# A change to a kernel

A Trainium2 kernel in Tile for eight cores. Each change is traced through the code before it is run; then its result is given, and at the end why.

## The inputs

From the reference program:

~~~python
kernel_name = 'mk_xattn_seq_d2_seqx_r4_f9a3ee'
~~~

The reference program's inputs, by name, type and shape, before any split over the cores:

~~~text
x: bfloat16 [128, 128, 256]
ctx_1024: bfloat16 [128, 128, 256]
mask_1x1xSxS2_fk1: bfloat16 [1, 1, 128, 128]
mask_Bx1x1xS2_fk0: bfloat16 [128, 1, 1, 128]
L0_xattn_mask: bfloat16 [256, 256]
L0_xattn_wq: bfloat16 [128, 16, 3]
L0_xattn_wk: bfloat16 [128, 16, 3]
L0_xattn_wv: bfloat16 [128, 16, 3]
L0_xattn_gamma: bfloat16 [128]
L0_xattn_beta: bfloat16 [128]
L1_xattn_mha1_wq: bfloat16 [256, 256]
L1_xattn_mha1_bq: bfloat16 [256]
L1_xattn_mha1_wk: bfloat16 [256, 256]
L1_xattn_mha1_bk: bfloat16 [256]
L1_xattn_mha1_wv: bfloat16 [256, 256]
L1_xattn_mha1_bv: bfloat16 [256]
L1_xattn_mha1_wo: bfloat16 [256, 256]
L1_xattn_mha1_bo: bfloat16 [256]
L1_xattn_mha2_wq: bfloat16 [256, 256]
L1_xattn_mha2_bq: bfloat16 [256]
L1_xattn_mha2_wk: bfloat16 [256, 256]
L1_xattn_mha2_bk: bfloat16 [256]
L1_xattn_mha2_wv: bfloat16 [256, 256]
L1_xattn_mha2_bv: bfloat16 [256]
L1_xattn_mha2_wo: bfloat16 [256, 256]
L1_xattn_mha2_bo: bfloat16 [256]
L1_xattn_ffn_w1: bfloat16 [256, 1024]
L1_xattn_ffn_b1: bfloat16 [1024]
L1_xattn_ffn_w2: bfloat16 [1024, 256]
L1_xattn_ffn_b2: bfloat16 [256]
L1_xattn_ln1_g: bfloat16 [256]
L1_xattn_ln1_b: bfloat16 [256]
L1_xattn_ln2_g: bfloat16 [256]
L1_xattn_ln2_b: bfloat16 [256]
L1_xattn_ln3_g: bfloat16 [256]
L1_xattn_ln3_b: bfloat16 [256]
~~~

## The kernel

This version passes the check below.

~~~python
from concourse import bass, mybir
from concourse.masks import make_identity
F32 = mybir.dt.float32
BF = mybir.dt.bfloat16
ACT = mybir.ActivationFunctionType
ALU = mybir.AluOpType
AX = mybir.AxisListType
NU = 8
LAG = 4
SHIFT2 = 30.0
SUM_LO, SUM_HI = 1e-30, 1e30
def input_shard_spec():
    ax = ("core_a", "core_b", "hbm")
    return {
        "x": (ax, None, None),
        "ctx_1024": (ax, None, None),
        "mask_Bx1x1xS2_fk0": (ax, None, None, None),
    }
class NS:
    pass
def bc(ap, n):
    return ap.unsqueeze(1).to_broadcast([128, n, ap.shape[1]])
def load_unit(tc, P, W, u, ins):
    nc = tc.nc
    ts = []
    for n, src in (("xp", "x"), ("cp", "ctx_1024")):
        t = P.io.tile([128, 2, 258], BF, name=n, bufs=2 if W.safe else {"xp": 4, "cp": 7}[n])
        nc.sync.dma_start(out=t[:, :, 1:257], in_=ins[src][bass.ds(2 * u, 2), :, :].rearrange("b c l -> c b l"))
        nc.gpsimd.tensor_copy(t[:, :, 0:258:257], t[:, :, 2:256:253])
        ts.append(t)
    return ts
def setup_a(tc, ins, P):
    nc = tc.nc
    W = NS()
    W.safe = False
    c = P.const
    m8 = c.tile([128, 8], F32, name="m8")
    nc.gpsimd.memset(m8[:], 1.0)
    nc.gpsimd.affine_select(out=m8[:], in_=m8[:], pattern=[[-16, 8]], compare_op=ALU.is_ge, fill=0.0, base=0, channel_multiplier=1)
    nc.gpsimd.affine_select(out=m8[:], in_=m8[:], pattern=[[16, 8]], compare_op=ALU.is_ge, fill=0.0, base=15, channel_multiplier=-1)
    W.ident = c.tile([128, 128], BF, name="ident")
    make_identity(nc, W.ident[:])
    wc = {}
    for n in ("wq", "wk", "wv"):
        wc[n] = c.tile([128, 16, 3], BF, name="w_c" + n)
        nc.scalar.dma_start(out=wc[n][:], in_=ins["L0_xattn_" + n][:, :, :])
    W.io0 = load_unit(tc, P, W, 0, ins)
    m0 = c.tile([128, 2, 256], BF, name="w_m0")
    nc.sync.dma_start(out=m0[:], in_=ins["L0_xattn_mask"][:, :].rearrange("(t p) k -> p t k", p=128))
    meo = c.tile([128, 2], F32, name="meo")
    W.me, W.mo = meo[:, 0:1], meo[:, 1:2]
    for n in ("wq", "wk", "wv"):
        wt = c.tile([128, 3, 128], BF, name="ct" + n)
        ps = P.ps.tile([128, 3, 128], BF, name="ps_w", tag="a")
        for t in range(3):
            ex = P.tmp.tile([128, 8, 16], BF, name="ex")
            nc.vector.tensor_tensor(out=ex[:], in0=bc(wc[n][:, :, t], 8), in1=m8[:].unsqueeze(2).to_broadcast([128, 8, 16]), op=ALU.mult)
            nc.tensor.transpose(ps[:, t, :], ex[:].rearrange("p g i -> p (g i)"), W.ident[:])
        nc.vector.tensor_copy(wt[:], ps[:])
        setattr(W, "c" + n, wt)
        if n == "wq":
            nc.vector.tensor_reduce(out=meo[:], in_=m8[:].rearrange("p (g e) -> p e g", e=2), axis=AX.X, op=ALU.add)
    e0 = c.tile([128, 2, 256], BF, name="e0")
    nc.scalar.activation(e0[:], m0[:], ACT.Exp, scale=-1e9)
    W.e0 = e0
    W.eps = {}
    for e in (1e-5, 1e-6):
        W.eps[e] = c.tile([128, 1], F32, name="eps%d" % len(W.eps))
        nc.vector.memset(W.eps[e][:], e)
    W.onec = c.tile([128, 1], BF, name="onec")
    nc.vector.memset(W.onec[:], 1.0)
    W.va0 = [c.tile([128, 4, 8, 17], BF, name="va0_%d" % i) for i in range(3)]
    W.va1 = [c.tile([128, 2, 16, 17], BF, name="va1_%d" % i) for i in range(3)]
    W.va2 = [c.tile([128, 2, 16, 17], BF, name="va2_%d" % i) for i in range(3)]
    for v in W.va0 + W.va1 + W.va2:
        nc.vector.memset(v[:, :, :, 16:17], 1.0)
    return W
def setup_b(tc, ins, P, W):
    nc = tc.nc
    c = P.const
    def load(name, shape, ap, eng):
        t = c.tile(shape, BF, name="w_" + name)
        eng.dma_start(out=t[:], in_=ap)
        return t
    W.g0 = load("g0", [128, 128], ins["L0_xattn_gamma"][:].unsqueeze(0).to_broadcast([128, 128]), nc.sync)
    W.b0 = load("b0", [128, 128], ins["L0_xattn_beta"][:].unsqueeze(0).to_broadcast([128, 128]), nc.sync)
    for n in ("wk", "wq", "wv", "wo"):
        setattr(W, "mha1" + n, load("mha1" + n, [128, 2, 256], ins["L1_xattn_mha1_" + n][:, :].rearrange("(t p) f -> p t f", p=128), nc.sync))
    rows = c.tile([28, 128], BF, name="vrows")
    names = ["mha1_bq", "mha1_bk", "mha1_bv", "mha2_bq", "mha2_bk", "mha2_bv", "ln1_g", "ln1_b", "ln2_g", "ln2_b"]
    r = 0
    W.col = {}
    for i, n in enumerate(names):
        nc.sync.dma_start(out=rows[r:r + 2, :], in_=ins["L1_xattn_" + n][:].rearrange("(t p) -> t p", p=128))
        W.col[n] = r
        r += 2
    nc.sync.dma_start(out=rows[r:r + 8, :], in_=ins["L1_xattn_ffn_b1"][:].rearrange("(t p) -> t p", p=128))
    W.col["ffn_b1"] = r
    mb = load("mb", [128, 128], ins["mask_1x1xSxS2_fk1"][0, 0, 0:1, :].to_broadcast([128, 128]), nc.sync)
    brow = c.tile([1, 3, 256], BF, name="brow")
    for i, n in enumerate(("mha1_bo", "mha2_bo", "ffn_b2")):
        nc.sync.dma_start(out=brow[:, i, :], in_=ins["L1_xattn_" + n][:].unsqueeze(0))
    m2 = load("m2", [16, 128], ins["mask_Bx1x1xS2_fk0"][:, 0, 0, :], nc.sync)
    for n in ("wk", "wq", "wv", "wo"):
        setattr(W, "mha2" + n, load("mha2" + n, [128, 2, 256], ins["L1_xattn_mha2_" + n][:, :].rearrange("(t p) f -> p t f", p=128), nc.sync))
    W.w1 = load("w1", [128, 2, 1024], ins["L1_xattn_ffn_w1"][:, :].rearrange("(t p) f -> p t f", p=128), nc.sync)
    W.w2 = load("w2", [128, 8, 256], ins["L1_xattn_ffn_w2"][:, :].rearrange("(t p) f -> p t f", p=128), nc.sync)
    W.g3 = load("g3", [128, 256], ins["L1_xattn_ln3_g"][:].unsqueeze(0).to_broadcast([128, 256]), nc.sync)
    W.b3 = load("b3", [128, 256], ins["L1_xattn_ln3_b"][:].unsqueeze(0).to_broadcast([128, 256]), nc.sync)
    ps = P.ps.tile([128, 28], BF, name="ps_v", tag="a")
    nc.tensor.transpose(ps[:], rows[:], W.ident[0:28, 0:28])
    W.cols = c.tile([128, 28], F32, name="cols")
    nc.vector.tensor_copy(W.cols[:], ps[:])
    colsb = c.tile([128, 28], BF, name="colsb")
    nc.vector.tensor_copy(colsb[:], W.cols[:])
    W.ones2 = c.tile([128, 128], BF, name="ones2")
    nc.vector.memset(W.ones2[:], 0.0)
    nc.vector.memset(W.ones2[0:1, :], 1.0)
    W.brows = c.tile([128, 3, 256], BF, name="brows")
    nc.vector.memset(W.brows[:], 0.0)
    for i, k in enumerate(("mha1", "mha2")):
        ps = P.ps.tile([1, 256], F32, name="ps_b", tag="a")
        cv = W.col[k + "_bv"]
        for t in range(2):
            nc.tensor.matmul(ps[:], colsb[:, cv + t:cv + t + 1], getattr(W, k + "wo")[:, t, :], start=(t == 0), stop=(t == 1))
        nc.vector.tensor_tensor(out=W.brows[0:1, i, :], in0=ps[:], in1=brow[:, i, :], op=ALU.add)
    nc.vector.tensor_copy(W.brows[0:1, 2, :], brow[:, 2, :])
    W.rg, W.rb = {}, {}
    for i, n in ((1, "ln1"), (2, "ln2")):
        W.rg[n] = load("rg" + n, [128, 256], ins["L1_xattn_%s_g" % n][:].unsqueeze(0).to_broadcast([128, 256]), nc.sync)
        t = load("rb" + n, [128, 256], ins["L1_xattn_%s_b" % n][:].unsqueeze(0).to_broadcast([128, 256]), nc.sync)
        ps = P.ps.tile([128, 256], F32, name="ps_r", tag="a")
        nc.tensor.matmul(ps[:], W.ones2[:], W.brows[:, i, :], start=True, stop=True)
        W.rb[n] = c.tile([128, 256], BF, name="rbb" + n)
        nc.vector.tensor_tensor(out=W.rb[n][:], in0=ps[:], in1=t[:], op=ALU.add)
    ps = P.ps.tile([128, 16], BF, name="ps_m2", tag="a")
    nc.tensor.transpose(ps[:], m2[:], W.ident[0:16, 0:16])
    W.m2c = c.tile([128, 16], F32, name="m2c")
    nc.vector.tensor_scalar(W.m2c[:], ps[:], -1e9, -SHIFT2, op0=ALU.mult, op1=ALU.add)
    W.mb = mb
    pieces = (-3992977408.0, -7012352.0, -10240.0)
    assert sum(pieces) == -4e9
    pid3 = c.tile([128, 4], F32, name="pid3")
    nc.gpsimd.iota(pid3[:], pattern=[[-32, 4]], base=0, channel_multiplier=1, allow_small_or_imprecise_dtypes=True)
    sel = c.tile([128, 3, 4], F32, name="sel")
    for i in range(3):
        nc.vector.tensor_scalar(sel[:, i, :], pid3[:], float(i), pieces[i], op0=ALU.is_equal, op1=ALU.mult)
    val = c.tile([128, 1], F32, name="val")
    nc.vector.tensor_reduce(out=val[:], in_=sel[:], axis=AX.XY, op=ALU.add)
    W.crow = c.tile([128, 512], BF, name="crow")
    nc.vector.memset(W.crow[:], 1.0)
    nc.vector.tensor_scalar(W.crow[:], W.crow[:], val[:], None, op0=ALU.mult)
    mm = c.tile([128, 1], F32, name="mm")
    nc.vector.tensor_reduce(out=mm[:], in_=mb[:], axis=AX.X, op=ALU.min)
    W.mmb = c.tile([128, 1], F32, name="mmb")
    nc.vector.tensor_scalar(W.mmb[:], mm[:], 1e9, None, op0=ALU.mult)
def rstd_of(nc, P, W, mv, n, eps):
    ln = P.st.tile([128, 4], F32, name="ln")
    nc.scalar.activation(ln[:, 0:n], mv[:, 0:n, 1], ACT.Ln, bias=W.eps[eps][:])
    rs = P.st.tile([128, 4], F32, name="rs")
    nc.scalar.activation(rs[:, 0:n], ln[:, 0:n], ACT.Exp, scale=-0.5)
    return rs
def masked_pair(nc, P, W, qf, shape, tag):
    qe = P.w.tile(shape, BF, name="qe" + tag)
    qo = P.w.tile(shape, BF, name="qo" + tag)
    nc.vector.tensor_scalar(qe[:], qf[:], W.me, None, op0=ALU.mult)
    nc.gpsimd.tensor_scalar(qo[:], qf[:], W.mo, 1.0, op0=ALU.mult, op1=ALU.mult)
    return qe, qo
def rc_of(P, W, u, o):
    if W.safe:
        return P.st.tile([128, 16], F32, name="src")[:]
    return P.rc[:, 96 * u + o:96 * u + o + 16]
def causal(nc, p, n):
    nc.gpsimd.affine_select(out=p, in_=p, pattern=[[0, n], [1, 128]], compare_op=ALU.is_ge, fill=0.0, base=0, channel_multiplier=-1)
def layer0(tc, P, W, u, ins):
    nc = tc.nc
    xp, cp = W.io0 if u is P.u0 else load_unit(tc, P, W, u, ins)
    psq = P.ps.tile([128, 2, 256], F32, name="psq", tag="a")
    for t in range(3):
        nc.tensor.matmul(psq[:], W.cwq[:, t, :], xp[:, :, t:t + 256], start=(t == 0), stop=(t == 2))
    qf = P.w.tile([128, 2, 256], BF, name="qf0")
    nc.scalar.copy(qf[:], psq[:])
    qe, qo = masked_pair(nc, P, W, qf, [128, 2, 256], "0")
    yield
    psk = P.ps.tile([128, 2, 256], F32, name="psk", tag="a")
    for t in range(3):
        nc.tensor.matmul(psk[:], W.cwk[:, t, :], cp[:, :, t:t + 256], start=(t == 0), stop=(t == 2))
    kf = P.w.tile([128, 2, 256], BF, name="kf0")
    nc.vector.tensor_copy(kf[:], psk[:])
    yield
    psv = P.ps.tile([128, 4, 128], F32, name="psv", tag="a")
    for b in range(2):
        for kt in range(2):
            for t in range(3):
                nc.tensor.matmul(psv[:, b * 2 + kt, :], cp[:, b, kt * 128 + t:kt * 128 + t + 128], W.cwv[:, t, :], start=(t == 0), stop=(t == 2))
    va = W.va0[0 if W.safe else u % 3]
    nc.scalar.copy(va[:, :, :, 0:16], psv[:].rearrange("p k (h d) -> p k h d", d=16))
    yield
    pt0, pt1 = {}, {}
    sc = float(8.0 ** -0.5)
    def scores0(b):
        ss = [P.ps2.tile([128, 2, 512], F32, name="s2", tag="s") for _ in range(2)]
        for e, q in ((0, qe), (1, qo)):
            for g in range(4):
                r = 32 * g
                nc.tensor.matmul(ss[g // 2][:, g % 2, e * 256:(e + 1) * 256], kf[r:r + 32, b, 0:128], q[r:r + 32, b, :], start=True, stop=True)
        for half in range(2):
            p = P.pt.tile([128, 4, 256], BF, name="pt0")
            nc.scalar.activation(p[:].rearrange("p (g e) q -> p g (e q)", g=2), ss[half][:], ACT.Exp, scale=sc)
            causal(nc, p[:, :, 0:128], 4)
            pt0[b, half] = p
    def scores1():
        ss = [P.ps2.tile([128, 2, 512], F32, name="s2", tag="s") for _ in range(2)]
        for b in range(2):
            for e, q in ((0, qe), (1, qo)):
                for g in range(4):
                    r = 32 * g
                    o = (b * 2 + e) * 128
                    nc.tensor.matmul(ss[g // 2][:, g % 2, o:o + 128], kf[r:r + 32, b, 128:256], q[r:r + 32, b, 128:256], start=True, stop=True)
        for half in range(2):
            p = P.pt.tile([128, 8, 128], BF, name="pt1")
            nc.scalar.activation(p[:].rearrange("p (g e) q -> p g (e q)", g=2), ss[half][:], ACT.Exp, scale=sc)
            causal(nc, p[:], 8)
            pt1[half] = p
    if not W.safe:
        scores1()
        yield
        yield
        scores0(0)
        yield
        yield
        scores0(1)
        yield
        yield
    xr = P.w.tile([128, 4, 128], F32, name="xr")
    mv = P.st.tile([128, 4, 2], F32, name="mv")
    bs = P.st.tile([128, 4, 6], F32, name="bs")
    for b in range(2):
        po = P.ps.tile([128, 16, 17], F32, name="po", tag="a")
        for qt in range(2):
            for h in range(8):
                if W.safe:
                    r, q = 32 * (h // 2), (qe, qo)[h % 2]
                    pT = safe_head(nc, P, W, q[r:r + 32, b, qt * 128:(qt + 1) * 128], kf[r:r + 32, b, :], W.M0[:, qt, :], sc)
                    for kt in range(2):
                        nc.tensor.matmul(po[:, qt * 8 + h, :], pT[:, kt, :], va[:, b * 2 + kt, h, :], start=(kt == 0), stop=(kt == 1))
                    continue
                half, ge = h // 4, h % 4
                o, m = qt * 8 + h, min(3, 8 - h)
                nc.tensor.matmul(po[:, o:o + m, :], pt0[b, half][:, ge, qt * 128:(qt + 1) * 128], va[:, b * 2, h:h + m, :], start=True, stop=(qt == 0))
                if qt == 1:
                    nc.tensor.matmul(po[:, o:o + m, :], pt1[half][:, (ge // 2) * 4 + b * 2 + ge % 2, :], va[:, b * 2 + 1, h:h + m, :], start=False, stop=True)
        psx = P.ps.tile([128, 2, 128], BF, name="psx", tag="a")
        for qt in range(2):
            nc.tensor.transpose(psx[:, qt, :], xp[:, b, 1 + qt * 128:129 + qt * 128], W.ident[:])
        rc = rc_of(P, W, u, 16 * b)
        nc.vector.reciprocal(rc, po[:, :, 16])
        on = P.w.tile([128, 16, 16], F32, name="on0")
        nc.vector.tensor_tensor(out=on[:], in0=po[:, :, 0:16], in1=rc.unsqueeze(2).to_broadcast([128, 16, 16]), op=ALU.mult)
        nc.vector.tensor_tensor(out=xr[:, 2 * b:2 * b + 2, :], in0=psx[:], in1=on[:].rearrange("p (t h) d -> p t (h d)", t=2), op=ALU.add)
        yield
        for qt in range(2):
            nc.vector.bn_stats(out=bs[:, 2 * b + qt, :], in_=xr[:, 2 * b + qt, :])
        for qt in range(2):
            nc.vector.bn_aggr(out=mv[:, 2 * b + qt, :], in_=bs[:, 2 * b + qt, :])
    yield
    rs = rstd_of(nc, P, W, mv, 4, 1e-5)
    yield
    z = P.w.tile([128, 4, 128], BF, name="z0")
    for i in range(4):
        nc.vector.tensor_scalar(z[:, i, :], xr[:, i, :], mv[:, i, 0:1], rs[:, i:i + 1], op0=ALU.subtract, op1=ALU.mult)
    x1 = P.l.tile([128, 4, 128], BF, name="x1")
    nc.vector.tensor_tensor(out=x1[:], in0=z[:], in1=bc(W.g0[:], 4), op=ALU.mult)
    nc.vector.tensor_tensor(out=x1[:], in0=x1[:], in1=bc(W.b0[:], 4), op=ALU.add)
    return x1, cp
def context(tc, P, W, cp):
    nc = tc.nc
    psc = P.ps.tile([128, 4, 128], BF, name="psc", tag="a")
    for b in range(2):
        for t in range(2):
            nc.tensor.transpose(psc[:, b * 2 + t, :], cp[:, b, 1 + t * 128:129 + t * 128], W.ident[:])
    cT = P.l.tile([128, 4, 128], BF, name="cT", bufs=2)
    nc.vector.tensor_copy(cT[:], psc[:])
    return cT
def mha(tc, P, W, u, k, xq, xkv, res=None):
    nc = tc.nc
    first = k == "mha1"
    wq, wk, wv, wo = (getattr(W, k + n) for n in ("wq", "wk", "wv", "wo"))
    xq4 = xq[:].rearrange("p (b t) c -> p b t c", b=2)
    xk4 = xkv[:].rearrange("p (b t) c -> p b t c", b=2)
    def proj(w, x4, bias, name):
        ps = P.ps.tile([128, 2, 2, 128], F32, name="psp", tag="a")
        for t in range(2):
            for dt in range(2):
                nc.tensor.matmul(ps[:, t, :, :], w[:, dt, t * 128:(t + 1) * 128], x4[:, :, dt, :], start=(dt == 0), stop=(dt == 1))
        o = P.w.tile([128, 2, 2, 128], BF, name=name)
        cb = W.col[k + bias]
        nc.vector.tensor_tensor(out=o[:].rearrange("p t b c -> p t (b c)"), in0=ps[:].rearrange("p t b c -> p t (b c)"),
                                in1=W.cols[:, cb:cb + 2].unsqueeze(2).to_broadcast([128, 2, 256]), op=ALU.add)
        return o
    qf = proj(wq, xq4, "_bq", "qf" + k)
    yield
    kf = proj(wk, xk4, "_bk", "kf" + k)
    qe, qo = masked_pair(nc, P, W, qf, [128, 2, 2, 128], k)
    yield
    psv = P.ps.tile([128, 2, 256], F32, name="psv1", tag="a")
    for b in range(2):
        for dt in range(2):
            nc.tensor.matmul(psv[:, b, :], xk4[:, b, dt, :], wv[:, dt, :], start=(dt == 0), stop=(dt == 1))
    if first:
        va = W.va1[0 if W.safe else u % 3]
        nc.scalar.copy(va[:, :, :, 0:16], psv[:].rearrange("p b (h d) -> p b h d", d=16))
    else:
        va = W.va2[0 if W.safe else u % 3]
        nc.scalar.copy(va[:, :, :, 0:16], psv[:].rearrange("p b (h d) -> p b h d", d=16))
    yield
    ats = []
    for b in range(2):
        pts = []
        if not W.safe:
            ss = [P.ps2.tile([128, 2, 512], F32, name="s2", tag="s") for _ in range(2)]
            if first:
                for g in range(4):
                    r = 32 * g
                    nc.tensor.matmul(ss[g // 2][:, g % 2, :], W.mb[r:r + 32, :], W.crow[r:r + 32, :], start=True, stop=False)
            for t in range(2):
                for e, q in ((0, qe), (1, qo)):
                    for g in range(4):
                        r = 32 * g
                        o = (t * 2 + e) * 128
                        nc.tensor.matmul(ss[g // 2][:, g % 2, o:o + 128], kf[r:r + 32, t, b, :], q[r:r + 32, t, b, :], start=not first, stop=(not first or (t == 1 and e == 1)))
            bias = W.mmb[:] if first else W.m2c[:, 2 * u + b:2 * u + b + 1]
            for half in range(2):
                p = P.pt.tile([128, 2, 4, 128], BF, name="ptm")
                nc.scalar.activation(p[:].rearrange("p g e q -> p g (e q)"), ss[half][:], ACT.Exp, scale=0.25, bias=bias)
                pts.append(p)
            yield
            yield
        po = P.ps.tile([128, 16, 17], F32, name="po1", tag="a")
        for h in range(16):
            t, g, e = h // 8, (h % 8) // 2, h % 2
            if W.safe:
                r, q = 32 * g, (qe, qo)[e]
                pT = safe_head(nc, P, W, q[r:r + 32, t, b, :], kf[r:r + 32, t, b, :], (W.M1 if first else W.M2[b])[:], 0.25)
                nc.tensor.matmul(po[:, h, :], pT[:, 0, :], va[:, b, h, :], start=True, stop=True)
                continue
            m = min(3, 16 - h)
            nc.tensor.matmul(po[:, h:h + m, :], pts[g // 2][:, g % 2, t * 2 + e, :], va[:, b, h:h + m, :], start=True, stop=True)
        rc = rc_of(P, W, u, (32 if first else 64) + 16 * b)
        nc.vector.reciprocal(rc, po[:, :, 16])
        at = P.w.tile([128, 16, 16], BF, name="at" + k)
        nc.vector.tensor_tensor(out=at[:], in0=po[:, :, 0:16], in1=rc.unsqueeze(2).to_broadcast([128, 16, 16]), op=ALU.mult)
        ats.append(at)
    yield
    psT = P.ps.tile([128, 4, 128], BF, name="psT", tag="a")
    for b in range(2):
        for t in range(2):
            nc.tensor.transpose(psT[:, b * 2 + t, :], ats[b][:, 8 * t:8 * t + 8, :].rearrange("p h d -> p (h d)"), W.ident[:])
    aT = P.w.tile([128, 4, 128], BF, name="aT" + k)
    nc.vector.tensor_copy(aT[:], psT[:])
    yield
    psy = P.ps.tile([128, 2, 256], F32, name="psy", tag="a")
    for b in range(2):
        if first:
            nc.tensor.matmul(psy[:, b, :], W.ones2[:], W.brows[:, 0, :], start=True, stop=False)
            for t in range(2):
                nc.tensor.matmul(psy[:, b, t * 128:(t + 1) * 128], xq[:, b * 2 + t, :], W.ident[:], start=False, stop=False)
        for t in range(2):
            nc.tensor.matmul(psy[:, b, :], aT[:, b * 2 + t, :], wo[:, t, :], start=(not first and t == 0), stop=(t == 1))
    z = yield from norm(tc, P, W, psy, "1" if first else "2", res)
    yield
    name = "ln1" if first else "ln2"
    psz = P.ps.tile([128, 2, 2, 128], BF, name="psz", tag="a")
    for b in range(2):
        for t in range(2):
            nc.tensor.transpose(psz[:, b, t, :], z[:, b, t * 128:(t + 1) * 128], W.ident[:])
    o = P.l.tile([128, 4, 128], BF, name="o" + name)
    o4 = o[:].rearrange("p (b t) c -> p b t c", b=2)
    cg, cb = W.col[name + "_g"], W.col[name + "_b"]
    for t in range(2):
        nc.vector.tensor_scalar(o4[:, :, t, :], psz[:, :, t, :], W.cols[:, cg + t:cg + t + 1], W.cols[:, cb + t:cb + t + 1], op0=ALU.mult, op1=ALU.add)
    rn = P.l.tile([128, 2, 256], BF, name="r" + name, bufs=3)
    nc.gpsimd.tensor_tensor(out=rn[:], in0=z[:], in1=bc(W.rg[name][:], 2), op=ALU.mult)
    nc.gpsimd.tensor_tensor(out=rn[:], in0=rn[:], in1=bc(W.rb[name][:], 2), op=ALU.add)
    return o, rn
def norm(tc, P, W, psy, tag, r):
    nc = tc.nc
    ys = P.w.tile([128, 2, 256], F32, name="ys")
    if r is None:
        nc.scalar.copy(ys[:], psy[:])
    else:
        nc.vector.tensor_tensor(out=ys[:], in0=psy[:], in1=r[:], op=ALU.add)
    yield
    bs = P.st.tile([128, 4, 6], F32, name="bs")
    mv = P.st.tile([128, 4, 2], F32, name="mv")
    for b in range(2):
        nc.vector.bn_stats(out=bs[:, b, :], in_=ys[:, b, :])
    for b in range(2):
        nc.vector.bn_aggr(out=mv[:, b, :], in_=bs[:, b, :])
    yield
    rs = rstd_of(nc, P, W, mv, 2, 1e-6)
    yield
    z = P.w.tile([128, 2, 256], BF, name="z" + tag)
    for b in range(2):
        nc.vector.tensor_scalar(z[:, b, :], ys[:, b, :], mv[:, b, 0:1], rs[:, b:b + 1], op0=ALU.subtract, op1=ALU.mult)
    return z
def ffn(tc, P, W, u, x2, r):
    nc = tc.nc
    x4 = x2[:].rearrange("p (b t) c -> p b t c", b=2)
    hT = P.w.tile([128, 8, 2, 128], BF, name="hT")
    cb = W.col["ffn_b1"]
    for mp in range(4):
        ps = P.ps.tile([128, 2, 2, 128], F32, name="psh", tag="a")
        for i in range(2):
            m = 2 * mp + i
            for dt in range(2):
                nc.tensor.matmul(ps[:, i, :, :], W.w1[:, dt, m * 128:(m + 1) * 128], x4[:, :, dt, :], start=(dt == 0), stop=(dt == 1))
        for i in range(2):
            m = 2 * mp + i
            if W.safe or u >= 4 or mp % 2 == 0:
                nc.scalar.activation(hT[:, m, :, :], ps[:, i, :, :], ACT.Relu, bias=W.cols[:, cb + m:cb + m + 1])
            else:
                nc.vector.tensor_scalar(hT[:, m, :, :], ps[:, i, :, :], W.cols[:, cb + m:cb + m + 1], 0.0, op0=ALU.add, op1=ALU.max)
        yield
    psy = P.ps.tile([128, 2, 256], F32, name="psy", tag="a")
    for b in range(2):
        for m in range(8):
            nc.tensor.matmul(psy[:, b, :], hT[:, m, b, :], W.w2[:, m, :], start=(m == 0), stop=(m == 7))
    z = yield from norm(tc, P, W, psy, "3", r)
    yield
    ot = P.w.tile([128, 514], BF, name="ofin")
    o = ot[:, 0:512].rearrange("p (b l) -> p b l", b=2)
    eng = nc.vector if W.safe or u >= NU - 3 else nc.gpsimd
    eng.tensor_tensor(out=o, in0=z[:], in1=bc(W.g3[:], 2), op=ALU.mult)
    eng.tensor_tensor(out=o, in0=o, in1=bc(W.b3[:], 2), op=ALU.add)
    return ot
def send(tc, P, u, o, out):
    nc = tc.nc
    n = o.shape[1]
    every = P.ev.tile([128, 8, n], BF, name="every%d" % n, tag="e")
    with tc.collective(replica_groups=[list(range(8))], shared_outs=[every[:]], sems=1, stream=u) as cc:
        (recv,) = cc.sems
        inc = cc.remote_dma_broadcast_einops(every[:], o, remote_sem=recv, repeat="R p f -> S p R f")
        cc.wait_inc(recv, inc, acquire=[every[:]])
    dst = out[:, :, :].rearrange("(r n) c l -> n c r l", r=8)
    for b in range(2):
        nc.sync.dma_start(out=dst[2 * u + b], in_=every[:, :, b * 256:(b + 1) * 256])
    return every
def good_parts(tc, P, W, ins, dst):
    nc = tc.nc
    n = 96 * NU
    ok = P.const.tile([128, 8], F32, name="okc")
    tri = P.tmp.tile([128, 2, 256], BF, name="tri", bufs=1)
    nc.gpsimd.memset(tri[:], 1.0)
    nc.gpsimd.affine_select(out=tri[:], in_=tri[:], pattern=[[128, 2], [-1, 256]], compare_op=ALU.is_ge, fill=0.0, base=0, channel_multiplier=1)
    j0 = P.tmp.tile([128, 2, 256], BF, name="j0", bufs=1)
    nc.vector.scalar_tensor_tensor(j0[:], W.e0[:], 1.0, tri[:], op0=ALU.mult, op1=ALU.is_equal, accum_out=ok[:, 0:1])
    nc.vector.memset(ok[:, 1:2], 0.0)
    mf = P.const.tile([128, 128], BF, name="w_mf")
    nc.sync.dma_start(out=mf[:], in_=ins["mask_1x1xSxS2_fk1"][0, 0, :, :])
    nc.vector.scalar_tensor_tensor(j0[:, 0, 0:128], mf[:], 1.0, W.mb[:], op0=ALU.mult, op1=ALU.is_equal, accum_out=ok[:, 2:3])
    junk = P.tmp.tile([128, n], F32, name="junkr")
    nc.vector.tensor_scalar(junk[:], P.rc[:], 1.0 / SUM_HI, 0.0, op0=ALU.is_ge, op1=ALU.add, accum_out=ok[:, 3:4])
    nc.vector.tensor_scalar(junk[:], P.rc[:], 1.0 / SUM_LO, 0.0, op0=ALU.is_le, op1=ALU.add, accum_out=ok[:, 4:5])
    tot = P.st.tile([128, 1], F32, name="tot")
    nc.vector.tensor_reduce(out=tot[:], in_=ok[:, 0:5], axis=AX.X, op=ALU.add)
    nc.vector.tensor_scalar(dst, tot[:].to_broadcast([128, 2]), float(2 * n + 5 * 128), None, op0=ALU.is_equal)
def good_count(tc, P, W, parts):
    nc = tc.nc
    ps = P.ps.tile([1, 8], F32, name="ps_g", tag="a")
    nc.tensor.matmul(ps[:], W.onec[:], parts, start=True, stop=True)
    sm = P.st.tile([1, 1], F32, name="sm")
    nc.vector.tensor_reduce(out=sm[:], in_=ps[:], axis=AX.X, op=ALU.add)
    cnt = P.const.tile([1, 1], mybir.dt.int32, name="cnt")
    nc.vector.tensor_copy(cnt[:], sm[:])
    return cnt
def safe_head(nc, P, W, q, k, mask, scale):
    n = k.shape[1]
    s = P.ps.tile([128, n], F32, name="ss", tag="s")
    nc.tensor.matmul(s[:], q, k, start=True, stop=True)
    lg = P.w.tile([128, n], F32, name="lg")
    nc.vector.scalar_tensor_tensor(lg[:], s[:], scale, mask, op0=ALU.mult, op1=ALU.add)
    mx = P.st.tile([128, 1], F32, name="mx")
    nc.vector.tensor_reduce(out=mx[:], in_=lg[:], axis=AX.X, op=ALU.max)
    nc.vector.tensor_scalar(lg[:], lg[:], mx[:], None, op0=ALU.subtract)
    p = P.w.tile([128, n], BF, name="sp")
    nc.scalar.activation(p[:], lg[:], ACT.Exp)
    pT = P.ps.tile([128, n // 128, 128], BF, name="spT", tag="t")
    for t in range(n // 128):
        nc.tensor.transpose(pT[:, t, :], p[:, t * 128:(t + 1) * 128], W.ident[:])
    o = P.w.tile([128, n // 128, 128], BF, name="pTs")
    nc.vector.tensor_copy(o[:], pT[:])
    return o
def safe_pass(tc, P, W, ins, out):
    nc = tc.nc
    W.safe = True
    W.M0 = P.const.tile([128, 2, 256], F32, name="M0")
    W.M1 = P.const.tile([128, 128], F32, name="M1")
    t0 = P.w.tile([128, 2, 256], BF, name="t0")
    nc.sync.dma_start(out=t0[:], in_=ins["L0_xattn_mask"][:, :].rearrange("(t p) k -> p t k", p=128))
    nc.vector.tensor_scalar(W.M0[:], t0[:], -1e9, None, op0=ALU.mult)
    t1 = P.w.tile([128, 128], BF, name="t1")
    nc.sync.dma_start(out=t1[:], in_=ins["mask_1x1xSxS2_fk1"][0, 0, :, :])
    nc.vector.tensor_scalar(W.M1[:], t1[:], -1e9, None, op0=ALU.mult)
    res = P.const.tile([128, 2 * NU, 256], BF, name="res")
    with tc.For_i(0, NU, 1) as i:
        W.M2 = []
        for b in range(2):
            t2 = P.w.tile([128, 128], BF, name="t2")
            nc.sync.dma_start(out=t2[:], in_=ins["mask_Bx1x1xS2_fk0"][bass.ds(2 * i + b, 1), 0, 0, :].to_broadcast([128, 128]))
            m = P.w.tile([128, 128], F32, name="M2")
            nc.vector.tensor_scalar(m[:], t2[:], -1e9, None, op0=ALU.mult)
            W.M2.append(m)
        g = body(tc, P, W, i, ins)
        try:
            while True:
                next(g)
        except StopIteration as e:
            nc.vector.tensor_copy(res[:, bass.ds(2 * i, 2), :], e.value[:, 0:512].rearrange("p (b l) -> p b l", b=2))
    for u in range(NU):
        send(tc, P, u, res[:, 2 * u:2 * u + 2, :].rearrange("p b l -> p (b l)"), out)
def unit(tc, P, W, u, ins, out):
    o = yield from body(tc, P, W, u, ins)
    yield
    last = u == NU - 1
    if last:
        good_parts(tc, P, W, ins, o[:, 512:514])
    every = send(tc, P, u, o[:] if last else o[:, 0:512], out)
    if last:
        P.cnt = good_count(tc, P, W, every[:, :, 512])
def body(tc, P, W, u, ins):
    x1, cp = yield from layer0(tc, P, W, u, ins)
    yield
    o1, r1 = yield from mha(tc, P, W, u, "mha1", x1, x1)
    cT = context(tc, P, W, cp)
    yield
    o2, r2 = yield from mha(tc, P, W, u, "mha2", o1, cT, r1)
    yield
    return (yield from ffn(tc, P, W, u, o2, r2))
def run(gens, lag, at_step):
    live, step = [], 0
    gens = list(gens)
    while gens or live:
        if step in at_step:
            at_step[step]()
        if gens and step % lag == 0:
            live.append(gens.pop(0))
        for g in list(live):
            try:
                next(g)
            except StopIteration:
                live.remove(g)
        step += 1
def kernel(tc, ins, outs):
    nc = tc.nc
    P = NS()
    with tc.sbuf_pool(name="const", bufs=1) as P.const:
        with (
            tc.sbuf_pool(name="tmp", bufs=2) as P.tmp,
            tc.sbuf_pool(name="io", bufs=4) as P.io,
            tc.sbuf_pool(name="w", bufs=2) as P.w,
            tc.sbuf_pool(name="l", bufs=4) as P.l,
            tc.sbuf_pool(name="st", bufs=12) as P.st,
            tc.sbuf_pool(name="pt", bufs=6) as P.pt,
            tc.sbuf_pool(name="ev", bufs=3) as P.ev,
            tc.psum_pool(name="ps", bufs=4) as P.ps,
            tc.psum_pool(name="ps2", bufs=2) as P.ps2,
        ):
            P.rc = P.const.tile([128, 96 * NU], F32, name="rcs")
            nc.scalar.preload_act_table_set("natural_log_exp_and_others")
            P.u0 = 0
            W = setup_a(tc, ins, P)
            gens = [unit(tc, P, W, u, ins, outs[0]) for u in range(NU)]
            run(gens, LAG, {4: lambda: setup_b(tc, ins, P, W)})
        good = nc.values_load(P.cnt[:], min_val=0, max_val=1024)
        with tc.If(good < 1024):
            with (
                tc.sbuf_pool(name="s_const", bufs=1) as P.const,
                tc.sbuf_pool(name="s_io", bufs=1) as P.io,
                tc.sbuf_pool(name="s_w", bufs=1) as P.w,
                tc.sbuf_pool(name="s_l", bufs=2) as P.l,
                tc.sbuf_pool(name="s_st", bufs=4) as P.st,
                tc.sbuf_pool(name="s_ev", bufs=2) as P.ev,
                tc.psum_pool(name="s_ps", bufs=2) as P.ps,
            ):
                P.u0 = None
                safe_pass(tc, P, W, ins, outs[0])
~~~

## The check

Each version is built for the chip and then run in the instruction-level simulator with its race detector on. The run must end, and the outputs must be finite and agree with the reference within bounds. A version can fail by a data race, a semaphore race, a deadlock, NaN or inf, wrong values, a read of memory that it has not written, or a refusal by the build. The simulator fills memory that was never written with NaN and refuses most reads of bytes that still belong to an earlier tile. Tile gives a tile its slot at its first write; tiles of one tag take their slots in the order in which the code first writes them, while other ready work may be reordered; a deadlock over slots is found when the kernel is built.

## Change 1, to the kernel above

~~~diff
--- before.py
+++ after.py
@@ -6,7 +6,7 @@
 ALU = mybir.AluOpType
 AX = mybir.AxisListType
 NU = 8
-LAG = 4
+LAG = 5
 SHIFT2 = 30.0
 SUM_LO, SUM_HI = 1e-30, 1e30
 def input_shard_spec():
~~~

### Trace

1. There is one hunk: `LAG = 4` becomes `LAG = 5`. It is used only in `run(gens, LAG, {4: ...})`, through `if gens and step % lag == 0`. It names no buffer, shape or semaphore. It changes how the code interleaves the eight units, and so the order of first writes in tags that distant calls of a unit share, such as PSUM "a" (4) and "s" (2), `ys` in `w` (2), `ptm` in `pt` and `mv` in `st`; in `io`, `l` and "e" (3) the units still write in order, but at another spacing.

2. Starts: units enter at steps 0, 5, 10, 15, 20, 25, 30 and 35 instead of 0, 4, ..., 28. `at_step[4]` still fires `setup_b` at step 4. Is anything from `setup_b` used before it? Unit 0 has made calls 0 to 3 by then (q, k, v, `scores1`), which use only `setup_a` names. `W.g0` is first read after the last yield of `layer0`, and `W.cols` later still. Unit 1 previously entered right after `setup_b`; now it enters one step later. Every name therefore exists before use, and this closes.

3. Yield count for one unit: `layer0` occupies calls 0 to 13, `mha1` starts at call 14, `context` runs at 27, `mha2` starts at 28, `ffn` at 42, `norm` of the FFN runs at 46 to 49, `ofin` is made at 49 to 50, and the send comes at 51. These numbers do not depend on the lag. Unit 7 ends at step 86.

4. `io`: `xp` lives from call 0 to the `psx` transposes at call 10. With lag 5 the units at 0, 5 and 10 overlap, 3 of 4 slots. `cp` lives from 0 to 27, so starts 0, 5, ..., 25 give 6 of 7 slots. Both counts fit.

5. `layer0` in `w`: `qe0` lives from 0 to 7 (`scores0(1)`), and the next units write at 5 and 10, so two are live. `xr` lives from 9 to 13, with the next at 14. `pt1` holds 2 tiles from 3 to 10, with the next unit at 8, giving 4 of 6. `pt0` is written at 5 and 7 and read at 9 and 10; the next unit writes at 10, after the older generator's read in that step. All fit.

6. `ptm`: `mha1` holds a pair from 17 to 21 and `mha2` from 31 to 35. At spacing 5 successive `mha1` intervals are disjoint (17-21, 22-26), and so are those of `mha2`. At most one of each is live, and the older generator runs first; the peak of 4 is under 6.

7. `ys` has 2 slots and is shared by three norms. Live calls are 23 to 26, 37 to 40 and 46 to 49. Modulo 5 they are 3,4,0,1; 2,3,4,0; 1,2,3,4. At residues 3 and 4 three are live. Is this a deadlock? The third write, from `mha1` at residue 3, waits until the FFN's `z3` reads its `ys` at residue 4. That `z3` needs `mv` and `rs`, first written at residues 2 and 3 by the older generator, so they precede the waiting write in the code. `z3` has its own tag, and its previous reader is `ofin`, one step after `z3`. Nothing on this path needs the waiting `ys`. The blocked `psy` occupies one of four "a" slots, and the others turn over. At lag 4 the intervals cover every residue, so three were already live there; the order argument is the same. No cycle results.

8. The other long tiles: `x1` lives from 13 to 23, at most 3 of 4. `rln1` lives from 27 to 37, with writes at 27, 32 and 37; at 37 the older reader comes first, so it stays within 3. `cT` lives from 27 to 30 and fits 2 slots. `oln2` lives from 41 to 45, `rln2` from 41 to 46, and `hT` from 42 to 46 against a next write at 47. `atmha1` takes two tiles at 19 and 21, read at 22; the next write is at 24. None is over.

9. PSUM: each "a" or "s" tile is filled and drained within one call, so the lag does not hold a slot across yields. Banks and `start` flags are unchanged.

10. `W.va0[u % 3]` is written at call 2 and read to 10, and unit u+3 writes it at 17. `va1` is written at 16, read to 21, and written next at 31. Program order keeps old reads before new writes, and Tile orders these accesses.

11. Sends occur at 51, 56, ..., 86 in unit order, one stream each, on every core alike. `good_parts` runs in unit 7 at the end, after all 96 columns per unit of `P.rc` were written. The engine choice `u >= NU - 3` tests the unit index only, so it does not depend on the lag.

12. The forecast is a pass. The riskiest place is the three-way share of `ys`, closed by the FFN's `rs` being written before the waiting `ys` in code order.

Verdict before the run: it passes the check (chance of passing: 93 in 100).

### Result

The version passed the check.

## Why change 1 passed

A near version deadlocked:

~~~text
concourse.bass_interp.DeadlockException: Deadlock detected!
Tile every512_4584 (needed by I-4586, InstRemoteDMABroadcastHostgenTriggerAnt from kernel.py::441) is waiting for a slot of tag 'e' of pool 'ev' (bufs=3); all of that tag's slots are held by every512_4102, every512_4302, every512_4474.
Tile cp_1468 (needed by I-1469, InstDMACopy from kernel.py::28) is waiting for a slot of tag 'cp' (without tag= or offset=, a tile's tag is its name) of pool 'io' (bufs=7); all of that tag's slots are held by cp_1173, cp_144, cp_270, cp_449, cp_576, cp_747, cp_944.
[cut]
~~~

From that version to this one:

~~~diff
--- before.py
+++ after.py
@@ -7,5 +7,5 @@
 AX = mybir.AxisListType
 NU = 8
-LAG = 3
+LAG = 5
 SHIFT2 = 30.0
 SUM_LO, SUM_HI = 1e-30, 1e30
~~~

A larger `LAG` leaves the longest-lived tile, `cp`, with fewer copies alive. Unit u writes its `cp` in call 0 (unit 0's is written earlier, in `setup_a`), and `context` reads it last in call 27, in the `psc` transposes. At `LAG = 5` the starts 0, 5, ..., 25 overlap unit 0's life, so six of the seven slots set by `"cp": 7` are used, and unit 6 (step 30) starts after unit 0's read. At 4 the count was exactly seven: unit 7 enters at step 28, one step after that read.

At 3, unit 7 enters at step 21 while unit 0 reads `cp` only at step 27, so eight are wanted. The message fits: `cp_1468` is the eighth, and seven tiles from `cp_144` on hold every slot.

The closing of the cycle is likely, since the message does not name it: unit 7's `psk` needs `cp_1468`, and the later `psc` of unit 0 shares tag "a". The rule that tiles of one tag are first written in code order keeps `psc` behind `psk`, so `cp_144` is never freed. The tag "e" entry is likely a further wait in the same stall; the message is cut and does not show how it joins. The build found the cycle, so no program resulted.

On a chip. No chip run of this version is shown, and a pass in the simulator leaves that open.

The trace in hindsight. The forecast was right. Step 4 decided it: `cp` "lives from 0 to 27", six of seven slots, recounts correctly. Step 3 is false in "`ofin` is made at 49 to 50": `z3` is made in call 49, a yield follows, and `ofin` is made in call 50 only. Step 12's "The riskiest place is the three-way share of `ys`" names the only tag that the trace counts over its slots at `LAG = 5`; but three live `ys` tiles already stood at `LAG = 4`, and the part of the near version's message shown, at `LAG = 3`, names `cp` and "e". Step 7's residues recount correctly, and the pass settles its deadlock question. Step 11 lists the sends but does not count the three "e" slots; the pass settles that too. The other counts hold.

To carry over. When the stagger between software-pipelined units changes, divide the longest tile lifetime in steps by the new lag and compare it with that tag's slots. Where the need exceeds the slots, check whether the freeing read sits behind the blocked unit in another tag's first-write order.
